# A change to a kernel

A Trainium2 kernel in raw Bass. Each change is traced through the code before it is run; then its result is given, and at the end why.

## The inputs

From the reference program:

~~~python
kernel_name = 'mk_adaln_d1_jaxref_r8_8db4d1'
~~~

The reference program's inputs, by name, type and shape:

~~~text
L0_attn_x: float32 [8, 512, 128]
L0_attn_qkv_w: float32 [384, 128]
L0_attn_qkv_b: float32 [384]
L0_attn_proj_w: float32 [128, 128]
L0_attn_proj_b: float32 [128]
L0_ffn_W_fc: float32 [512, 128]
L0_ffn_W_proj: float32 [128, 512]
L0_c: float32 [8, 128]
L0_wmod: float32 [128, 768]
~~~

## The kernel

This version passes the check below. Parts that the changes do not touch are left out, as marked.

~~~python
import numpy as np
import concourse.bass as bass
from concourse import mybir
from contextlib import ExitStack
F32 = mybir.dt.float32
BF16 = mybir.dt.bfloat16
ALU = mybir.AluOpType
ACT = mybir.ActivationFunctionType
AX = mybir.AxisListType
P = 128
NB, SEQ, D = 8, 512, 128
H, HD = 16, 8
NT = SEQ // P
NF = 4
NPART = 3
FR = NPART * NPART * HD
MR = 2
KX = 128
KS = KX - MR
SCALE = 1.0 / float(np.sqrt(HD))
EPS = 1e-5
MASKED = -1e30
C = 64
NC = SEQ // C
HALVES = 2 * NB
HP = 4
HH = 2 * HP
NP = H // 2
RING = 4
HALF = SEQ // 2
S_BANKS = []
# ... lines 32 to 35 left out
NS_FIRST = len(S_BANKS) // 2 + 1
S_BANKS.insert(NS_FIRST - 1, [(p, 1, 128 * p) for p in range(HP)])
S_SECOND = NS_FIRST - 1
NS = len(S_BANKS)
T_BANKS = [[(p, 0, 0)] for p in range(HP)]
# ... lines 41 to 44 left out
NU = len(T_BANKS)
FIRST_ORDER = sorted(range(NU), key=lambda v: T_BANKS[v][0][0] >= 2)
N_FIRST = sum(bank[0][0] < 2 for bank in T_BANKS)
PLACE_OF = {(p, kb): (v, col) for v, bank in enumerate(T_BANKS) for p, kb, col in bank}
SLOTS = NU * HALVES
PER_BATCH = 2 * NU
S_LEAD = 31
S_START = 22
S_RISE = 2
PV_ORDER = (0, 1, 7, 2, 6, 3, 5, 4)
PV_AFTER = {9: (0, 1, 7), 13: (2, 6)}
PV_LATE = {0: (3, 5), 1: (4,)}
PV_AFTER_FIRST = {14: (0, 1, 7), 16: (2, 6)}
PV_USED = [1] * 4 + [3] * 4 + [5] * 4 + [7] * 4 + [8] * 2
NPV = len(PV_ORDER)
T1, QK, V_ = 0, 1, 3
PROJ, T2, FC, Y_ = 0, 1, 2, 6
SETUP_TASKS = 3
D_TASKS = 7
FEAT_DMAS = 1 + NPART
Q_STORES = NPART
A_AT = {-16: T1, -13: QK, -9: QK + 1, 0: V_}
D_AT = {17: PROJ, 25: T2, 27: FC, 29: FC + 1, 31: FC + 2, 33: FC + 3}
Y_AT = {36: 0, 37: 1, 38: 2, 39: 3}
M_AT = 13
M_SECOND = 3
D_LAST = {17: PROJ, 23: T2, 24: FC, 25: FC + 1, 26: FC + 2, 27: FC + 3}
Y_LAST = {31: 0, 32: 1, 33: 2, 34: 3}
def scores_ahead(u):
    return min(NS * HALVES, -(-(u + 1) * NS // NU) + S_LEAD, S_START + S_RISE * (u + 1))
def bank_at(u):
    n, at = divmod(u, NU)
    return n, at, at if n else FIRST_ORDER[at]
def slot_of(n, v):
    return NU * n + (v if n else FIRST_ORDER.index(v))
def rows_made(n):
    return n + 2
def rows_placed(n):
    return 16 * (n // 2 + n % 2)
def spike_thresholds(beta=0.9, threshold=1.0, steps=5):
    f = np.float32
    def count(bits):
        y = np.array([bits], np.uint32).view(f)[0]
        mem, n = f(0), 0
        for _ in range(steps):
            reset = f(1) if mem - f(threshold) > 0 else f(0)
            mem = f(beta) * mem + y - reset * f(threshold)
            n += bool(mem - f(threshold) > 0)
        return n
# ... lines 94 to 101 left out
def reach(eng, sem, count):
    if count > 0:
        eng.wait_ge(sem, count)
def adaln_kernel(nc, x, wqk, bqk, wv, bv, wo, bo, wfc, wpr, ct, wmod, cosn, sinn, place, out):
# ... lines 106 to 108 left out
    q_scr = nc.dram_tensor("q_scr", (2, NPART, P, SEQ), BF16, kind="Internal").ap()
    k_scr = nc.dram_tensor("k_scr", (2, NPART, P, SEQ), BF16, kind="Internal").ap()
    r_scr = nc.dram_tensor("r_scr", (2, HH, SEQ), F32, kind="Internal").ap()
    g_scr = nc.dram_tensor("g_scr", (3 * NB, P), F32, kind="Internal").ap()
    with ExitStack() as ctx:
        def sb(name, shape, dt=F32):
            return ctx.enter_context(nc.sbuf_tensor(name, shape, dt))
        def pb(name):
            return ctx.enter_context(nc.psum_tensor(name, [P, 512], F32))
        def sem(name):
            return ctx.enter_context(nc.semaphore(name))
# ... lines 120 to 158 left out
        v32 = sb("v32", [P, 2, NC * NP, 32])
        qf = sb("qf", [P, RING, HH, SEQ], BF16)
        kf = sb("kf", [P, RING, HH, SEQ], BF16)
# ... lines 162 to 190 left out
        t_bank = [pb(f"t_bank{k}") for k in range(2)]
# ... lines 192 to 216 left out
        v_cleared = sem("v_cleared")
        v_placed_ones = sem("v_placed_ones")
# ... lines 219 to 225 left out
        var1_done = sem("var1_done")
        eps1_done = sem("eps1_done")
# ... lines 228 to 297 left out
        def before(b, task):
            return SETUP_TASKS + D_TASKS * b + task
        def freed(b, task):
            return 2 + (D_TASKS - 1) * b + task
        @block.sync
        def _(sp):
# ... lines 304 to 315 left out
            def load_x(b):
                reach(sp, xr_done, b - 3)
                reach(sp, xn1_done, b - 3)
                sp.dma_start(xa[:, b % 4], x_t[b]).then_inc(x_loaded[b % 4], 16)
            def store_part(b, qk, j):
                done = (part0_done, part1_done, split_done)[j]
                sp.wait_ge(done, 2 * b + qk + 1)
                reach(sp, feat[(2 * b - 3) % RING], 16 * FEAT_DMAS * ((2 * b - 3) // RING + 1))
                scr, stored_parts = ((q_scr, q_stored), (k_scr, k_stored))[qk]
                sp.dma_start(scr[b % 2, j], parts[:, qk, j, :]).then_inc(stored_parts, 16)
            def spread_queries(n, own=slice(0, HH), done=None):
                b, half = divmod(n, 2)
                heads = slice(HH * half + own.start, HH * half + own.stop)
                many = own.stop - own.start
                done = done or feat[n % RING]
                if n < RING:
                    sp.wait_ge(zeros_made[n], 2)
                sp.wait_ge(q_stored, 16 * Q_STORES * (b + 1))
                reach(sp, t_ready, NU * (n - RING + 1))
                q_rows = q_scr[b % 2].rearrange("i (d h) c -> (i d) h c", h=H)[:, heads]
                sp.dma_start(qf[0:FR, n % RING, own],
                             q_rows.unsqueeze(0).to_broadcast([NPART, NPART * HD, many, SEQ])).then_inc(done, 16)
            def spread_keys(n, own=slice(0, HH), done=None, some=None):
                b, half = divmod(n, 2)
                heads = slice(HH * half + own.start, HH * half + own.stop)
                many = own.stop - own.start
                done = done or feat[n % RING]
                m = HD * NPART
                first, last = (0, NPART) if some is None else some
                sp.wait_ge(k_stored, 16 * (Q_STORES * b + (2 if last < NPART else Q_STORES)))
                for j in range(first, last):
                    k_rows = k_scr[b % 2, j].rearrange("(d h) c -> d h c", h=H)[:, heads]
                    sp.dma_start(kf[m * j:m * (j + 1), n % RING, own],
                                 k_rows.unsqueeze(0).to_broadcast([NPART, HD, many, SEQ])).then_inc(done, 16)
            def spread(n, *some):
                spread_queries(n, *some)
                spread_keys(n, *some)
            def place_first_maxima(pairs):
                sp.wait_ge(m_free, pairs + 1)
                dst = qf[KS:KX, 0, HP * pairs:HP * (pairs + 1)].rearrange("r (p a) c -> r p (a c)", a=2)
                sp.dma_start(dst, mrow[0:MR * 2, :]).then_inc(first_rows[pairs], 16)
            def place_maxima(n):
                sp.wait_ge(m_free, rows_made(n))
                dst = qf[KS:KX, n % RING].rearrange("r (p a) c -> r p (a c)", a=2)
                sp.dma_start(dst, mrow[:, :]).then_inc(maxrow[n % 2], 16)
            def move_outputs(b, half):
                sp.wait_ge(o_free, 2 * b + half + 1)
                reach(sp, on_done, b)
                for j in range(HP):
                    sp.dma_start(den[16 * j:16 * (j + 1), half, :], o_raw[32 * j + 16:32 * j + 32:HD, half, :])\
                        .then_inc(den_moved[half], 16)
                for j in range(HP):
                    to = slice(64 * half + 16 * j, 64 * half + 16 * (j + 1))
                    sp.dma_start(o_t[to, :], o_raw[32 * j:32 * j + 16, half, :]).then_inc(o_moved[half], 16)
            def store_reciprocals(b, half):
                sp.wait_ge(rden_done, 2 * b + half + 1)
                sp.dma_start(r_scr[half].rearrange("h (q c) -> (h q) c", c=64), rden_c[:, half, :])\
                    .then_inc(rden_stored, 16)
            def spread_reciprocals(b, half):
                sp.wait_ge(rden_stored, 16 * (2 * b + half + 1))
                sp.dma_start(rden[64 * half:64 * (half + 1), :],
                             r_scr[half].unsqueeze(1).to_broadcast([HH, HD, SEQ])).then_inc(rden_spread, 16)
            def store_out(b):
                sp.wait_ge(y_done, b + 1)
                sp.dma_start(out_t[b], y_sb).then_inc(stored, 16)
            for qk in range(2):
                for j in range(NPART):
                    store_part(0, qk, j)
            spread(0, slice(0, HH // 2), first_feat)
            spread(0, slice(HH // 2, HH))
            spread(1)
            sp.wait_ge(ones_made, 1)
            for slot in (2, 3):
                sp.wait_ge(zeros_made[slot], 2)
            sp.dma_start(kf[KS:KX].rearrange("r s h c -> r (s h) c"),
                         ones_row[:, :].unsqueeze(1).to_broadcast([MR, RING * HH, SEQ])).then_inc(ones_placed, 16)
            load_x(2)
            sp.wait_ge(gates_out, 1)
            sp.dma_start(g_scr, gate_t[:, :]).then_inc(gates_stored, 16)
            for j in range(NPART):
                store_part(1, 0, j)
            place_first_maxima(0)
            spread_queries(2)
            for j in range(NPART):
                store_part(1, 1, j)
            spread_keys(2)
            place_first_maxima(1)
            for b in range(NB):
                if 0 < b < final:
                    store_part(b + 1, 1, 2)
                    spread_keys(2 * b + 2, some=(2, NPART))
                if b == 0:
                    sp.wait_ge(gates_stored, 16)
                    sp.dma_start(rows[:, :, :, :].rearrange("p w b f -> p (w b f)"),
                                 g_scr.rearrange("r f -> (r f)").unsqueeze(0).to_broadcast([P, 3 * NB * P]))\
                        .then_inc(rows_loaded, 16)
                if b > 0:
                    spread_reciprocals(b - 1, 0)
                    move_outputs(b - 1, 1)
                    store_reciprocals(b - 1, 1)
                    spread_reciprocals(b - 1, 1)
                if b + 3 < NB:
                    load_x(b + 3)
                place_maxima(2 * b + 1)
                if b + 1 < NB:
                    spread(2 * b + 3)
                if b > 1:
                    store_out(b - 2)
                move_outputs(b, 0)
                if b + 2 < NB:
                    for j in range(NPART):
                        store_part(b + 2, 0, j)
                    store_part(b + 2, 1, 0)
                if b + 1 < NB:
                    place_maxima(2 * b + 2)
                store_reciprocals(b, 0)
                if b + 2 < NB:
                    store_part(b + 2, 1, 1)
                    spread_queries(2 * b + 4)
                    spread_keys(2 * b + 4, some=(0, 2))
            spread_reciprocals(final, 0)
            store_out(final - 1)
# ... lines 438 to 443 left out
        def _(pe):
            def by_halves(bank, cols, weights, data, start=True, stop=True):
                for a in range(2):
                    own = slice(C * a, C * (a + 1))
                    last = nc.tensor.matmul(bank[own, cols], weights[:, own], data, start=start, stop=stop)
                return last
            def keep_warm(bank, cols, many=1):
                for _ in range(many):
                    by_halves(bank, slice(0, cols), ident[:, :], cos_sb[:, 0:cols])
            def scores_for_max(k):
                n, unit = divmod(k, NS)
                if k == 0:
                    pe.wait_ge(first_feat, 16 * FEAT_DMAS)
                elif unit == (0 if n else S_SECOND):
                    pe.wait_ge(feat[n % RING], 16 * FEAT_DMAS * (n // RING + 1))
                reach(pe, s_free, k - 2)
                bank, slot = s_bank[k % 3], n % RING
                blocks = S_BANKS[unit]
                for at, (p, i, col) in enumerate(blocks):
                    keys = C * (i + 1)
                    for a in range(2):
                        nc.tensor.matmul(bank[C * a:C * (a + 1), col:col + keys],
                                         qf[0:KS, slot, 2 * p + a, C * i:C * (i + 1)],
                                         kf[0:KS, slot, 2 * p + a, 0:keys], start=at == 0, stop=False)
                for at, (p, i, col) in enumerate(blocks):
                    end = col + C * (i + 1)
                    for a in range(2):
                        last = nc.tensor.matmul(bank[C * a:C * (a + 1), end - C:end], identb[:, C * a:C * (a + 1)],
                                                causal[:, C * a:C * (a + 1)], start=False, stop=at == len(blocks) - 1)
                last.then_inc(s_ready, 1)
            def transpose_first_maxima(pairs):
                pe.wait_ge(mparts_done, pairs + 1)
                reach(pe, m_free, pairs)
                pe.wait_ge(v_placed, 2 * 2)
                for i in range(NC):
                    to = m_bank[0:MR * 2, :].rearrange("m (a q) -> m a q", a=2)[:, :, C * i:C * (i + 1)]
                    last = nc.tensor.transpose(to, mparts_first[pairs][:, i].rearrange("p r h -> p (r h)"), identb[:, :])
                last.then_inc(m_ready, 1)
            def transpose_maxima(n):
                pe.wait_ge(mparts_done, rows_made(n))
                pe.wait_ge(m_free, rows_made(n - 1))
                if n % 2 == 0:
                    pe.wait_ge(a_free, 3 * min(n // 2 + 2, NB))
                else:
                    pe.wait_ge(v_placed, 2 * min((n - 1) // 2 + 2, NB))
                for i in range(NC):
                    to = m_bank[0:MR * HP, :].rearrange("m (a q) -> m a q", a=2)[:, :, C * i:C * (i + 1)]
                    last = nc.tensor.transpose(to, mparts[:, i].rearrange("p r h -> p (r h)"), identb[:, :])
                last.then_inc(m_ready, 1)
# ... lines 493 to 512 left out
            def probs_times_v(n, kb):
# ... lines 514 to 524 left out
                last.then_inc(pv_done, 1)
            def a_task(b, task):
                if task == T1:
                    if b > 1:
                        pe.wait_ge(m_free, rows_made(2 * b - 3))
                    reach(pe, v_placed, 2 * b)
                    pe.wait_ge(xn1_done, b + 1)
                    for t in range(NT):
                        last = nc.tensor.transpose(a_bank[:, P * t:P * (t + 1)], xn1[:, t, :], ident[:, :])
                elif task < V_:
                    i = task - QK
                    alone = b < 2 and i == 1
                    if alone and b == 0:
                        pe.wait_ge(d_free, 1)
                    elif alone:
                        pe.wait_ge(gates_out, 1)
                        pe.wait_ge(a_free, 3 + QK)
                    else:
                        pe.wait_ge(a_free, 3 * b + task)
                    last = by_halves(d_bank if alone else a_bank, slice(0, SEQ), wqk_sb[:, P * i:P * (i + 1)],
                                     hT[:, :])
                else:
                    pe.wait_ge(a_free, 3 * b + (2 if b < 2 else 3))
                    if b > 1:
                        pe.wait_ge(m_free, rows_made(2 * b - 2))
                    for kb in range(NC):
                        for a in range(2):
                            last = nc.tensor.matmul(a_bank[C * a:C * (a + 1), C * kb:C * (kb + 1)],
                                                    hT[:, C * kb:C * (kb + 1)], wv_sb[:, C * a:C * (a + 1)],
                                                    start=True, stop=True)
                last.then_inc(a_ready, 1)
# ... lines 556 to 588 left out
            def modulation():
                pe.wait_ge(c_loaded, 16 * C_LOADS)
                pe.wait_ge(mod_step, 3)
                for j in range(6):
                    last = nc.tensor.matmul(d_bank[:, NB * j:NB * (j + 1)], wmod_sb[:, P * j:P * (j + 1)],
                                            silu_c[:, :], start=True, stop=True)
                last.then_inc(d_ready, 1)
            def values_bias():
                pe.wait_ge(a_free, 3)
                pe.wait_ge(w2_loaded, 16 * W2_LOADS)
                nc.tensor.matmul(d_bank[:, 0:1], wo_sb[:, :], bv_sb[:, :], start=True, stop=True).then_inc(d_ready, 1)
            def gates_out_of_columns():
                pe.wait_ge(mod_step, 9)
                pe.wait_ge(d_free, 2)
                nc.tensor.transpose(d_bank[0:3 * NB, 0:P], gate[:, :, :].rearrange("p w b -> p (w b)"), ident[:, :])\
                    .then_inc(d_ready, 1)
            modulation()
            pe.wait_ge(const_done, 1)
            a_task(0, T1)
            pe.wait_ge(wqk_loaded, 16 * 2)
            a_task(0, QK)
            a_task(0, QK + 1)
            pe.wait_ge(wv_loaded, 16)
            a_task(0, V_)
            values_bias()
            pe.wait_ge(rotary_loaded, 16 * 2)
            keep_warm(t_bank[1], SEQ, 4)
            a_task(1, T1)
            keep_warm(t_bank[1], 256)
            a_task(1, QK)
            gates_out_of_columns()
            a_task(1, QK + 1)
            for k in range(NS_FIRST + 3):
                scores_for_max(k)
                keep_warm(t_bank[1], 160)
                if k == 5:
                    a_task(1, V_)
            transpose_first_maxima(0)
            for k in range(NS_FIRST + 3, scores_ahead(-1)):
                scores_for_max(k)
                keep_warm(t_bank[1], 160)
            pe.wait_ge(ones_placed, 16)
            for u in range(SLOTS):
                n, v = divmod(u, NU)
                b, at = divmod(u, PER_BATCH)
                for k in range(scores_ahead(u - 1), scores_ahead(u)):
                    scores_for_max(k)
                scores_for_exp(u)
                for kb in (PV_AFTER if n else PV_AFTER_FIRST).get(v, ()):
                    probs_times_v(n, kb)
                if n > 0:
                    for kb in PV_LATE.get(v, ()):
                        probs_times_v(n - 1, kb)
                if u == M_SECOND:
                    transpose_first_maxima(1)
                if v == M_AT and n + 1 < HALVES:
                    transpose_maxima(n + 1)
                if at in A_AT and 0 < b < final:
                    a_task(b + 1, A_AT[at])
                if at - PER_BATCH in A_AT and b + 2 < NB:
                    a_task(b + 2, A_AT[at - PER_BATCH])
                steps, products = (D_LAST, Y_LAST) if b == final else (D_AT, {})
                if at in steps and b > 0:
# ... lines 652 to 661 left out
            for i, bank in ((1, last_sums), (0, last_rows)):
# ... lines 663 to 666 left out
                last.then_inc(gathered, 1)
            keep_warm(t_bank[1], 256, 6)
            pe.wait_ge(on_done, NB)
            pe.wait_ge(wo_gated, NB)
# ... lines 671 to 677 left out
            pe.wait_ge(d_free, freed(final - 1, Y_ - 1))
            keep_warm(t_bank[1], 256, 4)
            for part in range(2):
                pe.wait_ge(last_xn, part + 1)
# ... lines 682 to 684 left out
                if part == 0:
                    keep_warm(t_bank[1], 256)
            def last_up(part, i):
                by_halves(last_hidden[part][i], slice(0, HALF), wfc_sb[:, P * i:P * (i + 1)],
                          h2T[:, HALF * part:HALF * (part + 1)]).then_inc(last_fc, 1)
            def last_down(part, i):
                pe.wait_ge(last_sq[part], i + 1)
                for t in (2 * part, 2 * part + 1):
                    cols = slice(P * t, P * (t + 1))
                    last = by_halves(last_results[part], cols, sq[:, i, cols], wpr_sb[:, i, :],
                                     i == 0 and t == 2 * part, i == NF - 1 and t == 2 * part + 1)
                if i == NF - 1:
                    last.then_inc(last_out, 1)
# ... lines 698 to 711 left out
        def _(act):
            def exponentials(u):
                n, _, v = bank_at(u)
                if n > 0:
                    act.wait_ge(pv_done, NPV * (n - 1) + PV_USED[v])
                act.wait_ge(t_ready, u + 1)
                nc.scalar.activation(probs[:, v, :], t_bank[u % 2][:, :], ACT.Exp, scale=SCALE).then_inc(e_done, 1)
            def first_maxima_out(pairs):
                act.wait_ge(m_ready, pairs + 1)
                if pairs:
                    act.wait_ge(first_rows[0], 16)
                nc.scalar.copy(mrow[0:MR * 2, :], m_bank[0:MR * 2, :]).then_inc(m_free, 1)
            def maxima_out(n):
                act.wait_ge(m_ready, rows_made(n))
                if n == 1:
                    act.wait_ge(first_rows[1], 16)
                else:
                    act.wait_ge(maxrow[(n - 1) % 2], rows_placed(n - 1))
                nc.scalar.copy(mrow[:, :], m_bank[0:MR * HP, :]).then_inc(m_free, 1)
            def modulate1(b):
                act.wait_ge(a_ready, 4 * b + T1 + 1)
                nc.scalar.activation(hT[:, :], a_bank[:, :], ACT.Identity, bias=mod[:, 0, b:b + 1],
                                     scale=mod[:, 1, b:b + 1]).then_inc(a_free, 1)
            def place_values(b):
                act.wait_ge(a_ready, 4 * b + V_ + 1)
                reach(act, pv_done, 2 * NPV * (b - 1))
                if b == 0:
                    act.wait_ge(v_placed_ones, 1)
                for a in range(2):
                    own = slice(C * a, C * (a + 1))
                    nc.scalar.copy(v32[own, b % 2, :, HD * a:HD * (a + 1)],
                                   a_bank[own, :].rearrange("k (g d) -> k g d", d=HD)).then_inc(v_placed, 1)
            def outputs(n):
                b, half = divmod(n, 2)
                act.wait_ge(pv_done, NPV * (n + 1))
                reach(act, o_moved[half], 16 * HP * b)
                reach(act, den_moved[half], 16 * HP * b)
                nc.scalar.copy(o_raw[:, half, :], o_bank[:, :]).then_inc(o_free, 1)
            def modulate2(b):
                act.wait_ge(d_ready, before(b, T2) + 1)
                nc.scalar.activation(h2T[:, :], d_bank[:, :], ACT.Identity, bias=mod[:, 3, b:b + 1],
                                     scale=mod[:, 4, b:b + 1]).then_inc(d_free, 1)
            def hidden(b, i):
                act.wait_ge(d_ready, before(b, FC + i) + 1)
                bank = late_hidden[i] if b == final - 1 else d_bank
                nc.scalar.activation(relu[:, i, :], bank[:, :], ACT.Relu).then_inc(d_free, 1)
            def square(b, i):
                act.wait_ge(d_free, freed(b, FC + i))
                act.wait_ge(d_ready, before(b, PROJ))
                nc.scalar.activation(sq[:, i, :], relu[:, i, :], ACT.Square).then_inc(sq_done, 1)
            def take_part(b, qk, j):
                reach(act, (q_stored, k_stored)[qk], 16 * Q_STORES * b)
                src, ready, done = ((whole, whole_done, part0_done), (rest, rest_done, part1_done))[j]
                act.wait_ge(ready, 2 * b + qk + 1)
                nc.scalar.copy(parts[:, qk, j, :], src[:, qk, :]).then_inc(done, 1)
            def clear(slot, features):
                nothing = probs[64:P, 0, 0:1].to_broadcast([64, HH * SEQ // 2])
                nc.scalar.copy(features[64:P, slot].rearrange("r h c -> r (h c)").bitcast(F32), nothing)\
                    .then_inc(zeros_made[slot], 1)
            act.wait_ge(zero_made, 1)
            clear(1, qf)
            act.wait_ge(c_loaded, 16 * C_LOADS)
            nc.scalar.activation(silu_e[:, :], ct_sb[:, :], ACT.Exp, scale=-1.0).then_inc(silu_exp, 1)
            clear(1, kf)
            clear(2, qf)
            clear(2, kf)
            act.wait_ge(mod_step, 3 + 2)
            modulate1(0)
            for j in range(2):
                take_part(0, 0, j)
            place_values(0)
            clear(3, qf)
            clear(3, kf)
            modulate1(1)
            act.wait_ge(d_ready, SETUP_TASKS)
            nc.scalar.copy(gate_t[:, :], d_bank[0:3 * NB, 0:P]).then_inc(gates_out, 1)
            take_part(1, 0, 0)
            place_values(1)
            take_part(1, 0, 1)
            first_maxima_out(0)
            for j in range(2):
                take_part(1, 1, j)
            TAKE_AT = {-9: (0, 0), -7: (0, 1), -5: (1, 0), -3: (1, 1)}
            RELU_AT = {28: 0, 30: 1, 32: 2, 34: 3}
            SQUARE_AT = {29: 0, 35: 3}
            RELU_LAST = {26: 0, 27: 1, 28: 2, 29: 3}
            SQUARE_LAST = {26: 0, 27: 1, 28: 2, 29: 3}
            for u in range(SLOTS):
                n, v = divmod(u, NU)
                b, at = divmod(u, PER_BATCH)
                relus, squares = (RELU_LAST, SQUARE_LAST) if b == final else (RELU_AT, SQUARE_AT)
                if v == M_AT + 1 and at in relus and b > 0:
                    hidden(b - 1, relus[at])
                if u == M_SECOND + 1:
                    first_maxima_out(1)
                if v == M_AT + 1 and n + 1 < HALVES:
                    maxima_out(n + 1)
                if v == 3 and n > 0:
                    outputs(n - 1)
                if at == 1 and 0 < b < final:
                    place_values(b + 1)
                if at - PER_BATCH == -14 and b + 2 < NB:
                    modulate1(b + 2)
                if at == (24 if b == final else 26) and b > 0:
                    modulate2(b - 1)
# ... lines 817 to 821 left out
                if at - PER_BATCH in TAKE_AT and b + 2 < NB:
                    take_part(b + 2, *TAKE_AT[at - PER_BATCH])
            outputs(HALVES - 1)
            for part in range(2):
                cols = slice(HALF * part, HALF * (part + 1))
                act.wait_ge(last_t2, part + 1)
                nc.scalar.activation(h2T[:, cols], last_turned[part][:, cols], ACT.Identity, bias=mod[:, 3, final:NB],
                                     scale=mod[:, 4, final:NB]).then_inc(last_h2, 1)
            for part in range(2):
                cols = slice(HALF * part, HALF * (part + 1))
                for i in range(NF):
                    act.wait_ge(last_fc, NF * part + i + 1)
                    nc.scalar.activation(relu[:, i, cols], last_hidden[part][i][:, 0:HALF], ACT.Relu)\
                        .then_inc(last_relu, 1)
                    if part:
                        act.wait_ge(last_relu, NF + i + 1)
                        nc.scalar.activation(sq[:, i, cols], relu[:, i, cols], ACT.Square).then_inc(last_sq[1], 1)
        @block.vector
        def _(dve):
            def maxima(k):
                n, unit = divmod(k, NS)
                if unit == 0 and n > 1:
                    dve.wait_ge(mparts_done, rows_made(n - 2))
                dve.wait_ge(s_ready, k + 1)
                bank, own = s_bank[k % 3], negmax[:, n % 2]
                blocks = S_BANKS[unit]
                for i in sorted({i for _, i, _ in blocks}):
                    same = [(p, col) for p, j, col in blocks if j == i]
                    (p, col), w = same[0], C * (i + 1)
                    cols = bank[:, col:col + w * len(same)].rearrange("q (p k) -> q p k", k=w)
                    last = nc.vector.tensor_reduce(own[:, i, p:p + len(same)], cols, AX.X, ALU.max, negate=True)
                last.then_inc(s_free, 1)
            def statistics(src, stats, step):
                for t in range(NT):
                    last = nc.vector.bn_stats(stats[:, t, :], src[:, t, :])
                last.then_inc(step, 1)
            def variances(b, stats, mv, step, var_done):
                dve.wait_ge(step, b + 1)
                for t in range(NT):
                    last = nc.vector.bn_aggr(mv[:, t, :], stats[:, t, :])
                last.then_inc(var_done, 1)
            def normalise(src, mv, rs, dst, done):
                for t in range(NT):
                    last = nc.vector.tensor_scalar(dst[:, t, :], src[:, t, :], mv[:, t, 0:1], rs[:, t:t + 1],
                                                   ALU.subtract, ALU.mult)
                last.then_inc(done, 1)
            def statistics1(b):
                dve.wait_ge(x_loaded[b % 4], 16 * (b // 4 + 1))
                statistics(xa[:, b % 4], st1, stat_step)
                variances(b, st1, mv1, stat_step, var1_done)
            def normalise1(b):
                dve.wait_ge(rs1_done, b + 1)
                reach(dve, a_ready, 4 * (b - 1) + T1 + 1)
                normalise(xa[:, b % 4], mv1, rs1, xn1, xn1_done)
            def rotary(b, qk, step, bank=a_bank):
                dve.wait_ge(a_ready, 4 * b + QK + qk + 1)
                reach(dve, whole_done if step == 0 else split_done, 2 * (b - 1) + qk + 1)
                to, of, dst, table = ((slice(0, P), slice(0, P), rot_c, cos_sb),
                                      (slice(0, 64), slice(64, P), rot_s, sin_sb),
                                      (slice(64, P), slice(0, 64), rot_s, sin_sb))[step]
                nc.vector.scalar_tensor_tensor(dst[to, qk, :], bank[of, :], bqk_sb[of, qk:qk + 1], table[of, :],
                                               ALU.add, ALU.mult).then_inc(rotated if step < 2 else a_free, 1)
            def reciprocals(b, half):
                dve.wait_ge(den_moved[half], 16 * HP * (b + 1))
                reach(dve, rden_stored, 16 * (2 * b + half - 1))
                nc.vector.reciprocal(rden_c[:, half, :], den[:, half, :]).then_inc(rden_done, 1)
            def residual1(b):
                dve.wait_ge(d_ready, before(b, PROJ) + 1)
                dve.wait_ge(xr_done, b + 1)
                reach(dve, y_done, b)
                nc.vector.tensor_tensor(x1[:, :, :], d_bank_t, xr[:, :, :], ALU.add).then_inc(x1_done, 1)
            def statistics2(b):
                dve.wait_ge(x1_done, b + 1)
                statistics(x1, st2, stat2_step)
                variances(b, st2, mv2, stat2_step, var2_done)
            def normalise2(b):
                dve.wait_ge(rs2_done, b + 1)
                normalise(x1, mv2, rs2, xn2, xn2_done)
            def square(b, i):
                dve.wait_ge(d_free, freed(b, FC + i))
                dve.wait_ge(d_ready, before(b, PROJ))
                nc.vector.tensor_tensor(sq[:, i, :], relu[:, i, :], relu[:, i, :], ALU.mult).then_inc(sq_done, 1)
            def spikes(b, i):
                if i == 0:
                    reach(dve, stored, 16 * b)
                    dve.wait_ge(d_ready, before(b, Y_) + 1)
                    nc.vector.tensor_scalar(count[:, 0, :], d_bank[:, :], theta[0], None, ALU.is_gt)\
                        .then_inc(count_step, 1)
                    return
                dve.wait_ge(count_step, 4 * b + i)
                nc.vector.scalar_tensor_tensor(count[:, i % 2, :], d_bank[:, :], theta[i],
                                               count[:, (i - 1) % 2, :], ALU.is_gt, ALU.add)\
                    .then_inc(count_step if i < 4 else d_free, 1)
            def gated_spikes(b):
                dve.wait_ge(d_free, freed(b, Y_))
                dve.wait_ge(rows_loaded, 16)
                nc.vector.scalar_tensor_tensor(
                    y_sb, count[:, 0, :].rearrange("p (t d) -> p t d", d=D), 0.2,
                    rows[:, 2, b:b + 1, :].to_broadcast([P, NT, D]), ALU.mult, ALU.mult).then_inc(ffn_done, 1)
            def silu():
                dve.wait_ge(silu_exp, 1)
                nc.vector.tensor_scalar_add(silu_r[:, :], silu_e[:, :], 1.0).then_inc(mod_step, 1)
                dve.wait_ge(mod_step, 1)
                nc.vector.reciprocal(silu_e[:, :], silu_r[:, :]).then_inc(mod_step, 1)
                dve.wait_ge(mod_step, 2)
                nc.vector.tensor_tensor(silu_c[:, :], ct_sb[:, :], silu_e[:, :], ALU.mult).then_inc(mod_step, 1)
            def modulation():
                dve.wait_ge(d_ready, 1)
                nc.vector.tensor_copy(mod[:, :, :].rearrange("p j b -> p (j b)"), d_bank[:, 0:6 * NB])\
                    .then_inc(d_free, 1)
                dve.wait_ge(d_free, 1)
                for j in (1, 4):
                    nc.vector.tensor_scalar_add(mod[:, j, :], mod[:, j, :], 1.0).then_inc(mod_step, 1)
            def gates():
                for n, j in enumerate((2, 5)):
                    nc.vector.tensor_scalar(sign[:, n, :], mod[:, j, :], 0.0, 2.0, ALU.is_ge, ALU.mult)
                    last = nc.vector.scalar_tensor_tensor(big[:, n, :], mod[:, j, :], -1.0, mod[:, j, :],
                                                          ALU.mult, ALU.max)
                last.then_inc(mod_step, 1)
                dve.wait_ge(mod_step, 6)
                nc.vector.tensor_scalar_max(big[:, :, :], big[:, :, :], 0.25).then_inc(mod_step, 1)
                dve.wait_ge(mod_step, 7)
                for n in range(2):
                    last = nc.vector.scalar_tensor_tensor(gate[:, 2 * n, :], sign[:, n, :], -1.0, big[:, n, :],
                                                          ALU.add, ALU.mult)
                last.then_inc(mod_step, 1)
                dve.wait_ge(d_ready, 2)
                dve.wait_ge(w2_loaded, 16 * W2_LOADS)
                nc.vector.tensor_tensor(bo_all[:, :], d_bank[:, 0:1], bo_sb[:, :], ALU.add).then_inc(d_free, 1)
                dve.wait_ge(mod_step, 8)
                dve.wait_ge(d_free, 2)
                nc.vector.tensor_scalar(gate[:, 1, :], gate[:, 0, :], bo_all[:, 0:1], None, ALU.mult)\
                    .then_inc(mod_step, 1)
            def first_k_parts():
                dve.wait_ge(a_free, 3)
                dve.wait_ge(whole_done, 1)
                nc.vector.tensor_tensor(whole[:, 1, :], rot_c[:, 1, :], rot_s[:, 1, :], ALU.add)\
                    .then_inc(whole_done, 1)
                dve.wait_ge(whole_done, 2)
                dve.wait_ge(part0_done, 1)
                nc.vector.tensor_copy(parts[:, 1, 0, :], whole[:, 1, :]).then_inc(part0_done, 1)
                dve.wait_ge(part0_done, 2)
                dve.wait_ge(rest_done, 1)
                nc.vector.tensor_tensor(rest[:, 1, :], whole[:, 1, :], parts[:, 1, 0, :], ALU.subtract)\
                    .then_inc(rest_done, 1)
                dve.wait_ge(rest_done, 2)
                dve.wait_ge(part1_done, 1)
                nc.vector.tensor_copy(parts[:, 1, 1, :], rest[:, 1, :]).then_inc(part1_done, 1)
                dve.wait_ge(part1_done, 2)
                dve.wait_ge(split_done, 1)
                nc.vector.tensor_tensor(parts[:, 1, 2, :], rest[:, 1, :], parts[:, 1, 1, :], ALU.subtract)\
                    .then_inc(split_done, 1)
            nc.vector.memset(probs[64:P, 0, 0:1], 0.0).then_inc(zero_made, 1)
            for features in (qf, kf):
                nc.vector.memset(features[64:P, 0].rearrange("r h c -> r (h c)").bitcast(F32), 0.0)\
                    .then_inc(zeros_made[0], 1)
            silu()
            statistics1(0)
            modulation()
            normalise1(0)
            dve.wait_ge(wqk_loaded, 16 * 2)
            dve.wait_ge(rotary_loaded, 16 * 2)
            for step in range(3):
                rotary(0, 0, step)
            for step in range(3):
                rotary(0, 1, step, bank=d_bank)
            first_k_parts()
            statistics1(1)
            normalise1(1)
            gates()
            for step in range(3):
                rotary(1, 0, step)
            for k in range(NS_FIRST):
                maxima(k)
            for step in range(3):
                rotary(1, 1, step, bank=d_bank)
            for k in range(NS_FIRST, scores_ahead(-1)):
                maxima(k)
            ROTARY_AT = {-12: (0, 0), -11: (0, 1), -10: (0, 2), -8: (1, 0), -7: (1, 1), -6: (1, 2)}
            SPIKES_AT = {46: (0, 1), 48: (2,), 50: (3, 4)}
            SQUARE_AT = {32: 1, 34: 2}
            for u in range(SLOTS):
                b, at = divmod(u, PER_BATCH)
                if b + 2 < NB:
                    if at == 0:
                        statistics1(b + 2)
                    if at == 3:
                        normalise1(b + 2)
                    if at - PER_BATCH in ROTARY_AT:
                        rotary(b + 2, *ROTARY_AT[at - PER_BATCH])
                if at == NU + 13:
                    reciprocals(b, 0)
                if b > 0:
                    if at == (8 if b == final else 9):
                        reciprocals(b - 1, 1)
# ... lines 1017 to 1024 left out
                if b > 1:
# ... lines 1026 to 1028 left out
                    if at + PER_BATCH == 51:
                        gated_spikes(b - 2)
                for k in range(scores_ahead(u - 1), scores_ahead(u)):
                    maxima(k)
            for i in range(4):
                spikes(final - 1, i)
# ... lines 1035 to 1060 left out
            def last_normalise(part):
                _, t2 = parts_of[part]
                dve.wait_ge(last_dev, part + 1)
                for t in (2 * part, 2 * part + 1):
                    last = nc.vector.tensor_scalar(xn2[:, t, :], x1_last[:, t, :], mv2[:, t, 0:1], rs2[:, t:t + 1],
                                                   ALU.subtract, ALU.mult)
                last.then_inc(last_xn, 1)
            def last_square(i):
                dve.wait_ge(last_relu, i + 1)
                nc.vector.tensor_tensor(sq[:, i, 0:HALF], relu[:, i, 0:HALF], relu[:, i, 0:HALF], ALU.mult)\
                    .then_inc(last_sq[0], 1)
# ... lines 1072 to 1099 left out
        def _(pool):
            def split_first_maxima(pairs):
                pool.wait_ge(s_free, (NS_FIRST, NS)[pairs])
                own = slice(2 * pairs, 2 * pairs + 2)
                own_parts = mparts_first[pairs]
                nc.gpsimd.tensor_copy(own_parts[:, :, 0, :], negmax[:, 0, :, own]).then_inc(mhigh_done, 1)
                pool.wait_ge(mhigh_done, pairs + 1)
                nc.gpsimd.tensor_tensor(own_parts[:, :, 1, :], negmax[:, 0, :, own], own_parts[:, :, 0, :],
                                        ALU.subtract).then_inc(mparts_done, 1)
            def split_maxima(n):
                pool.wait_ge(s_free, NS * (n + 1))
                pool.wait_ge(m_ready, rows_made(n - 1))
                nc.gpsimd.tensor_copy(mparts[:, :, 0, :], negmax[:, n % 2]).then_inc(mhigh_done, 1)
                pool.wait_ge(mhigh_done, rows_made(n))
                nc.gpsimd.tensor_tensor(mparts[:, :, 1, :], negmax[:, n % 2], mparts[:, :, 0, :],
                                        ALU.subtract).then_inc(mparts_done, 1)
            def inverse_deviation(b, mv, ve, rs, var_done, eps_done, done):
                pool.wait_ge(var_done, b + 1)
                nc.gpsimd.tensor_scalar(ve[:, :], mv[:, :, 1], EPS, 1.0, ALU.add, ALU.mult).then_inc(eps_done, 1)
                pool.wait_ge(eps_done, b + 1)
                nc.gpsimd.tensor_tensor(rs[:, :], ve[:, :], minus_half[:, :], ALU.pow).then_inc(done, 1)
            def deviation1(b):
                reach(pool, xn1_done, b)
                inverse_deviation(b, mv1, ve1, rs1, var1_done, eps1_done, rs1_done)
            def deviation2(b):
                reach(pool, xn2_done, b)
                inverse_deviation(b, mv2, ve2, rs2, var2_done, eps2_done, rs2_done)
            def rotary_sum(b, qk):
                pool.wait_ge(a_free, 3 * b + QK + qk + 1)
                nc.gpsimd.tensor_tensor(whole[:, qk, :], rot_c[:, qk, :], rot_s[:, qk, :], ALU.add)\
                    .then_inc(whole_done, 1)
            def left(b, qk, j):
                if j == 1:
                    pool.wait_ge(part0_done, 2 * b + qk + 1)
                    nc.gpsimd.tensor_tensor(rest[:, qk, :], whole[:, qk, :], parts[:, qk, 0, :], ALU.subtract)\
                        .then_inc(rest_done, 1)
                else:
                    pool.wait_ge(part1_done, 2 * b + qk + 1)
                    nc.gpsimd.tensor_tensor(parts[:, qk, 2, :], rest[:, qk, :], parts[:, qk, 1, :],
                                            ALU.subtract).then_inc(split_done, 1)
            def residual_in(b):
                pool.wait_ge(x_loaded[b % 4], 16 * (b // 4 + 1))
                reach(pool, x1_done, b)
                nc.gpsimd.tensor_tensor(xr[:, :, :], xa[:, b % 4], rows[:, 1, b:b + 1, :].to_broadcast([P, NT, D]),
                                        ALU.add).then_inc(xr_done, 1)
            def gate_projection(b):
                if b > 1:
                    pool.wait_ge(d_ready, before(b - 2, PROJ) + 1)
                nc.gpsimd.tensor_tensor(wo_g[:, b % 2, :], wo_sb[:, :], rows[:, 0, b, :], ALU.mult)\
                    .then_inc(wo_gated, 1)
            def normalise_outputs(b):
                for half in range(2):
                    pool.wait_ge(o_moved[half], 16 * HP * (b + 1))
                pool.wait_ge(rden_spread, 32 * (b + 1))
                if b > 0:
                    pool.wait_ge(d_ready, before(b - 1, PROJ) + 1)
                nc.gpsimd.tensor_tensor(o_n[:, :], o_t[:, :], rden[:, :], ALU.mult).then_inc(on_done, 1)
            def residual_out(b):
                pool.wait_ge(ffn_done, b + 1)
                nc.gpsimd.tensor_tensor(y_sb, y_sb, x1[:, :, :], ALU.add).then_inc(y_done, 1)
            nc.gpsimd.memset(v32[:, :, :, :], 0.0).then_inc(v_cleared, 1)
            nc.gpsimd.memset(ident[:, :], 0.0)
            nc.gpsimd.memset(identb[:, :], 0.0)
            nc.gpsimd.memset(causal[:, :], 0.0)
            nc.gpsimd.memset(causal_t[:, :], 0.0)
            nc.gpsimd.memset(ones_row[:, :], 1.0).then_inc(ones_made, 1)
            nc.gpsimd.memset(minus_half[:, :], -0.5).then_inc(const_step, 1)
            pool.wait_ge(const_step, 1)
            for tile in (ident, identb):
                nc.gpsimd.affine_select(out=tile[:, :], in_=tile[:, :], pattern=[[-1, P]], fill=1.0,
                                        compare_op=ALU.not_equal, base=0, channel_multiplier=1)
            nc.gpsimd.affine_select(out=causal_t[:, :], in_=causal_t[:, :], pattern=[[1, P]], fill=MASKED,
                                    compare_op=ALU.is_ge, base=0, channel_multiplier=-1)
            nc.gpsimd.affine_select(out=causal[:, :], in_=causal[:, :], pattern=[[-1, P]], fill=MASKED,
                                    compare_op=ALU.is_ge, base=0, channel_multiplier=1).then_inc(const_done, 1)
            deviation1(0)
            pool.wait_ge(xn1_done, 1)
            pool.wait_ge(v_cleared, 1)
            for a in range(2):
                ones = v32[:, :, :, 16 + HD * a:16 + HD * (a + 1)].rearrange("p k g d -> p (k g) d")
                nc.gpsimd.memset(ones, 1.0).then_inc(v_cleared, 1)
                pool.wait_ge(v_cleared, 2 + a)
                last = nc.gpsimd.affine_select(out=ones, in_=ones, pattern=[[0, 2 * NC * NP], [0, HD]], fill=0.0,
                                               compare_op=ALU.is_ge, base=(C - 1, -C)[a],
                                               channel_multiplier=(-1, 1)[a])
            last.then_inc(v_placed_ones, 1)
            rotary_sum(0, 0)
            left(0, 0, 1)
            left(0, 0, 2)
            deviation1(1)
            for qk in range(2):
                rotary_sum(1, qk)
                left(1, qk, 1)
                left(1, qk, 2)
                split_first_maxima(qk)
            for b in range(NB):
                if b + 2 < NB:
                    deviation1(b + 2)
                split_maxima(2 * b + 1)
                pool.wait_ge(rows_loaded, 16)
                if b > 0:
                    normalise_outputs(b - 1)
                if b > 1:
                    residual_out(b - 2)
                residual_in(b)
                gate_projection(b)
                if b > 0:
                    deviation2(b - 1)
                if b + 2 < NB:
                    rotary_sum(b + 2, 0)
                if b + 1 < NB:
                    split_maxima(2 * b + 2)
                if b + 2 < NB:
# ... lines 1213 to 1216 left out
                    left(b + 2, 1, 2)
            pool.wait_ge(o_moved[0], 16 * HP * NB)
            pool.wait_ge(rden_spread, 32 * final + 16)
            pool.wait_ge(d_ready, before(final - 1, PROJ) + 1)
            nc.gpsimd.tensor_tensor(o_n[0:64, :], o_t[0:64, :], rden[0:64, :], ALU.mult).then_inc(on_done, 1)
            for part in range(2):
                t2 = slice(2 * part, 2 * part + 2)
                pool.wait_ge(last_var, part + 1)
                nc.gpsimd.tensor_scalar(ve2[:, t2], mv2[:, t2, 1], EPS, 1.0, ALU.add, ALU.mult).then_inc(last_eps, 1)
                pool.wait_ge(last_eps, part + 1)
                nc.gpsimd.tensor_tensor(rs2[:, t2], ve2[:, t2], minus_half[:, t2], ALU.pow).then_inc(last_dev, 1)
            residual_out(final - 1)
def kernel(L0_attn_x, L0_attn_qkv_w, L0_attn_qkv_b, L0_attn_proj_w, L0_attn_proj_b, L0_ffn_W_fc,
# ... lines 1230 to 1233 left out
    qkv_w, qkv_b = np.asarray(L0_attn_qkv_w), np.asarray(L0_attn_qkv_b)
    by_feature = np.arange(D).reshape(H, HD).T.reshape(-1)
    p = np.arange(D)
    half, j, a, d = p // 64, p // 16 % 4, p // 8 % 2, p % 8
    by_place = (8 * half + 2 * j + a) * HD + d
    by_parity = ((2 * (p // 8 % 8) + p // 64) * HD + d)
    source, source_sum = np.zeros((2, P, P), np.float32)
    second = half == 1
# ... lines 1242 to 1244 left out
    pos = np.arange(SEQ, dtype=np.float32)
    freqs = (np.float32(1.0) / np.float32(10000.0) ** (np.arange(HD // 2, dtype=np.float32) / np.float32(HD // 2)))
    angles = freqs[(np.arange(D) // H) % (HD // 2)][:, None].astype(np.float32) * pos[None, :]
    signs = np.where(np.arange(D) < D // 2, 1.0, -1.0).astype(np.float32)[:, None]
    arrays = {
# ... lines 1250 to 1265 left out
    args = [nc.dram_tensor(f"in_{name}", v.shape, F32, kind="ExternalInput").ap() for name, v in arrays.items()]
    args.append(nc.dram_tensor("out_y", (NB, SEQ, D), F32, kind="ExternalOutput").ap())
# ... lines 1268 to 1271 left out
~~~

## The check

Each version is built for the chip and then run in the instruction-level simulator with its race detector on. The run must end, and the outputs must be finite and agree with the reference within bounds. A version can fail by a data race, a semaphore race, a deadlock, NaN or inf, wrong values, a read of memory that it has not written, or a refusal by the build. The simulator fills memory that was never written with NaN and refuses most reads of bytes that still belong to an earlier tile. The race detector takes semaphore waits and drains, with what follows from them, as order. Queue order serves between TensorE's matmuls and transposes, except in the row-tile case below; on another engine it does not order a compute instruction's write after an earlier compute instruction's read, whatever the distance. It also counts as data races, when nothing orders them, two engines on one PSUM bank and 32-partition quadrant, reads included; two matmuls from different row tiles of one tiling mode into one bank and quadrant; and two Pool instructions in which different Q7 cores both read or both write the same 16 partitions, the cores being counted from each operand's start partition. A wait on an engine's compute instruction covers its earlier compute instructions. Most reads of SBUF or PSUM bytes last written under another tensor's name are refused, padding included.

## Change 1, to the kernel above

~~~diff
--- before.py
+++ after.py
@@ -392,13 +392,11 @@
             load_x(2)
             sp.wait_ge(gates_out, 1)
             sp.dma_start(g_scr, gate_t[:, :]).then_inc(gates_stored, 16)
-            for j in range(NPART):
-                store_part(1, 0, j)
+            for qk in range(2):
+                for j in range(NPART):
+                    store_part(1, qk, j)
             place_first_maxima(0)
-            spread_queries(2)
-            for j in range(NPART):
-                store_part(1, 1, j)
-            spread_keys(2)
+            spread(2)
             place_first_maxima(1)
             for b in range(NB):
                 if 0 < b < final:
@@ -612,17 +610,16 @@
             a_task(0, V_)
             values_bias()
             pe.wait_ge(rotary_loaded, 16 * 2)
-            keep_warm(t_bank[1], SEQ, 4)
             a_task(1, T1)
             keep_warm(t_bank[1], 256)
             a_task(1, QK)
             gates_out_of_columns()
             a_task(1, QK + 1)
+            a_task(1, V_)
+            keep_warm(t_bank[1], 256, 2)
             for k in range(NS_FIRST + 3):
                 scores_for_max(k)
                 keep_warm(t_bank[1], 160)
-                if k == 5:
-                    a_task(1, V_)
             transpose_first_maxima(0)
             for k in range(NS_FIRST + 3, scores_ahead(-1)):
                 scores_for_max(k)
@@ -736,7 +733,7 @@
                 act.wait_ge(a_ready, 4 * b + V_ + 1)
                 reach(act, pv_done, 2 * NPV * (b - 1))
                 if b == 0:
-                    act.wait_ge(v_placed_ones, 1)
+                    act.wait_ge(v_placed_ones, 2)
                 for a in range(2):
                     own = slice(C * a, C * (a + 1))
                     nc.scalar.copy(v32[own, b % 2, :, HD * a:HD * (a + 1)],
@@ -777,20 +774,20 @@
             clear(2, kf)
             act.wait_ge(mod_step, 3 + 2)
             modulate1(0)
-            for j in range(2):
-                take_part(0, 0, j)
+            take_part(0, 0, 0)
             place_values(0)
+            take_part(0, 0, 1)
+            modulate1(1)
             clear(3, qf)
-            clear(3, kf)
-            modulate1(1)
             act.wait_ge(d_ready, SETUP_TASKS)
             nc.scalar.copy(gate_t[:, :], d_bank[0:3 * NB, 0:P]).then_inc(gates_out, 1)
+            clear(3, kf)
             take_part(1, 0, 0)
             place_values(1)
             take_part(1, 0, 1)
-            first_maxima_out(0)
             for j in range(2):
                 take_part(1, 1, j)
+            first_maxima_out(0)
             TAKE_AT = {-9: (0, 0), -7: (0, 1), -5: (1, 0), -3: (1, 1)}
             RELU_AT = {28: 0, 30: 1, 32: 2, 34: 3}
             SQUARE_AT = {29: 0, 35: 3}
@@ -932,7 +929,7 @@
                 dve.wait_ge(d_free, 1)
                 for j in (1, 4):
                     nc.vector.tensor_scalar_add(mod[:, j, :], mod[:, j, :], 1.0).then_inc(mod_step, 1)
-            def gates():
+            def gate_sizes():
                 for n, j in enumerate((2, 5)):
                     nc.vector.tensor_scalar(sign[:, n, :], mod[:, j, :], 0.0, 2.0, ALU.is_ge, ALU.mult)
                     last = nc.vector.scalar_tensor_tensor(big[:, n, :], mod[:, j, :], -1.0, mod[:, j, :],
@@ -945,6 +942,7 @@
                     last = nc.vector.scalar_tensor_tensor(gate[:, 2 * n, :], sign[:, n, :], -1.0, big[:, n, :],
                                                           ALU.add, ALU.mult)
                 last.then_inc(mod_step, 1)
+            def gates():
                 dve.wait_ge(d_ready, 2)
                 dve.wait_ge(w2_loaded, 16 * W2_LOADS)
                 nc.vector.tensor_tensor(bo_all[:, :], d_bank[:, 0:1], bo_sb[:, :], ALU.add).then_inc(d_free, 1)
@@ -979,6 +977,9 @@
             statistics1(0)
             modulation()
             normalise1(0)
+            statistics1(1)
+            gate_sizes()
+            normalise1(1)
             dve.wait_ge(wqk_loaded, 16 * 2)
             dve.wait_ge(rotary_loaded, 16 * 2)
             for step in range(3):
@@ -986,16 +987,12 @@
             for step in range(3):
                 rotary(0, 1, step, bank=d_bank)
             first_k_parts()
-            statistics1(1)
-            normalise1(1)
             gates()
             for step in range(3):
                 rotary(1, 0, step)
-            for k in range(NS_FIRST):
-                maxima(k)
             for step in range(3):
                 rotary(1, 1, step, bank=d_bank)
-            for k in range(NS_FIRST, scores_ahead(-1)):
+            for k in range(scores_ahead(-1)):
                 maxima(k)
             ROTARY_AT = {-12: (0, 0), -11: (0, 1), -10: (0, 2), -8: (1, 0), -7: (1, 1), -6: (1, 2)}
             SPIKES_AT = {46: (0, 1), 48: (2,), 50: (3, 4)}
@@ -1176,22 +1173,19 @@
             pool.wait_ge(xn1_done, 1)
             pool.wait_ge(v_cleared, 1)
             for a in range(2):
-                ones = v32[:, :, :, 16 + HD * a:16 + HD * (a + 1)].rearrange("p k g d -> p (k g) d")
-                nc.gpsimd.memset(ones, 1.0).then_inc(v_cleared, 1)
-                pool.wait_ge(v_cleared, 2 + a)
-                last = nc.gpsimd.affine_select(out=ones, in_=ones, pattern=[[0, 2 * NC * NP], [0, HD]], fill=0.0,
-                                               compare_op=ALU.is_ge, base=(C - 1, -C)[a],
-                                               channel_multiplier=(-1, 1)[a])
-            last.then_inc(v_placed_ones, 1)
+                ones = v32[C * a:C * (a + 1), :, :, 16 + HD * a:16 + HD * (a + 1)].rearrange("p k g d -> p (k g) d")
+                nc.gpsimd.memset(ones, 1.0).then_inc(v_placed_ones, 1)
+                pool.wait_ge(v_placed_ones, a + 1)
+            deviation1(1)
             rotary_sum(0, 0)
             left(0, 0, 1)
             left(0, 0, 2)
-            deviation1(1)
             for qk in range(2):
                 rotary_sum(1, qk)
                 left(1, qk, 1)
                 left(1, qk, 2)
-                split_first_maxima(qk)
+            for pairs in range(2):
+                split_first_maxima(pairs)
             for b in range(NB):
                 if b + 2 < NB:
                     deviation1(b + 2)
~~~

### Trace

1. Hunks in order.
- SP: all six `store_part(1, qk, j)` run before `place_first_maxima(0)`, then `spread(2)`. Touches `parts`, `q_scr[1]`, `k_scr[1]`, `qf`/`kf` slot 2.
- PE: `keep_warm(t_bank[1], SEQ, 4)` removed; `a_task(1, V_)` moves before the scores; one more `keep_warm`. Touches `t_bank[1]`, `a_bank`, `a_ready`.
- ACT `place_values(0)`: waits for `v_placed_ones` 2 instead of 1.
- ACT setup: `place_values(0)` before `take_part(0, 0, 1)`; `modulate1(1)` earlier; `clear(3, kf)` after the gate copy; `first_maxima_out(0)` after both `take_part(1, 1, j)`.
- DVE: `gates` split; `statistics1(1)`, `gate_sizes()`, `normalise1(1)` before the first rotary; all 22 first maxima after `rotary(1, 1, ...)`.
- Pool: ones in `v32` by two half-partition memsets; `deviation1(1)` before `rotary_sum(0, 0)`; both `split_first_maxima` after both `left` groups.

2. SP order. Does `place_first_maxima(0)` now wait on something behind itself? It needs `m_free` 1. The stores before it need `part0_done`, `part1_done` and `split_done` at 4. Count 4 of `part0_done` is ACT `take_part(1, 1, 0)`, which needs `whole_done` 4, from Pool `rotary_sum(1, 1)`, which needs `a_free` 6, from DVE `rotary(1, 1, 2)`. ACT runs both takes before `first_maxima_out(0)`, and Pool runs `left(1, 1, 2)` before `split_first_maxima(0)`. The takes wait for `q_stored` or `k_stored` 48, reached by batch 0's stores at the head of SP. None of these needs m_free, so the chain moves forward.

3. `spread(2)` needs `zeros_made[2]` 2, which SP has already waited for, and `q_stored` 96 and `k_stored` 96, both behind SP's own earlier stores. It is issued after `place_first_maxima(0)`. PE needs `feat[2]` only when k reaches 2*NS. `scores_ahead(-1)` is 22, and the loop grows by 2 per u. Whatever PE blocks on there, SP needs only `m_free` 1 to issue `spread(2)`, and that comes from setup. For `place_first_maxima(1)`, `m_free` 2 comes from u == 4 on ACT, after PE's transpose at u == 3, which waits for `mparts_done` 2 and `m_free` 1. ACT's `first_rows[0]` 16 is already issued by SP. No cycle is found.

4. SP's wait `zeros_made[slot]` 2 for slot 3 now depends on the gate copy, since `clear(3, kf)` follows `act.wait_ge(d_ready, SETUP_TASKS)`. That count 3 comes from `gates_out_of_columns`, which needs `mod_step` 9 (DVE `gates`, after `first_k_parts`) and PE past `a_task(1, QK)`, which needs `a_free` 4 from `modulate1(1)`, earlier on ACT. `first_k_parts` needs ACT's `take_part(0, 0, 1)`, also earlier, and Pool. No SP action past the batch 0 stores is needed.

5. Removed warm-up. Did it initialise `t_bank[1]` columns 256 to 511, which `exponentials` reads whole? The second unit is `FIRST_ORDER[1]`, bank `(1, 0, 0)`: key block 0, which all 512 queries attend to. The remaining banks hold, per pair, 448+64, 384+128 and 320+192 columns, and 256+256 for key block 4; that matches 18 banks in `PV_USED`. `scores_for_exp` is left out, but a whole-bank unit does not need the warm-up's bytes. The remaining warm-ups follow `pe.wait_ge(rotary_loaded, 16 * 2)` and `const_done`.

6. `a_task(1, V_)` early: it waits `a_free` 3+2 = 5. Counts: `modulate1(0)` 1, `rotary(0,0,2)` 2, `rotary(0,1,2)` 3, `modulate1(1)` 4, `rotary(1,0,2)` 5. Can another increment stand in? `modulate1(1)` needs `a_ready` 5, which PE gives only after `values_bias` waited for 3; `rotary(1, 0)` needs `a_ready` 6, behind `a_free` 4. So 5 means `a_bank` has been read. `rotary(1, 1)` reads `d_bank`, another bank. The counts stay fixed at 7 for QK+1 and 8 for V_, which `place_values(1)` waits for. The later transpose into `m_bank` waits for `v_placed` 4.

7. ACT `modulate1(1)` rewrites `hT`; `a_ready` 5 lies after PE's V_ of batch 0, closing that overwrite. `place_values(0)` needs `a_ready` 4; V_ of batch 0 needs only `a_free` 2, `wv_loaded` and earlier tasks. `take_part(0, 0, 1)` behind it needs Pool's `rest_done` 1, which needs `part0_done` 1 from the take before it. The clears read `probs[64:P, 0, 0:1]`, later overwritten by `exponentials`. ACT queue order alone would not serve, but `pe.wait_ge(ones_placed, 16)` stands before the exponent scores and SP's `ones_placed` DMA waited for `zeros_made[3]` 2, so `t_ready` carries the order.

8. DVE: does `statistics1(1)` overwrite `st1` or `mv1` too soon? `normalise1(0)` waited for `rs1_done` 1, which follows `var1_done` 1, so `st1` has been read and Pool has read `mv1`. The `bn_aggr` writes wait for `stat_step` 2, an increment later than `normalise1(0)` on DVE, so its reads of `mv1` are covered. The Trainium skill's VectorE page warns that the DRAIN does not make a same-engine read-after-write safe; this wait is explicit. `normalise1(1)` needs `rs1_done` 2 and `a_ready` 1, so batch 0's transposes have read `xn1`.

9. `gate_sizes`: `mod_step` is 5 after `modulation`, then 6, 7, 8, with waits at 6 and 7 inside. `gates` still waits for 8 before reading `gate[:, 0, :]`, then gives 9. `d_free` 1 was waited for before `mod` is read. ACT's wait for 5 still means both additions.

10. `normalise1(1)` blocks DVE until Pool's `deviation1(1)`. Pool reaches it after `xn1_done` 1 and the two memsets, with nothing from rotary. `deviation1(1)` rewrites `rs1` after `reach(pool, xn1_done, 1)`. The initial x loads are in lines left out; the wait is on the same semaphore as earlier.

11. Memsets: a = 0 sets partitions 0–63, columns 16–23; a = 1 sets 64–127, columns 24–31. The removed selects kept p ≤ 63 and p ≥ 64 for those columns and filled the rest with 0.0; now the rest is zero from the `v32` clear. The same values result, and the slice merges k (step 64*32) with g (step 32).

12. Pool cores: the memset at start partition 64 puts cores 0–3 on partitions the clear served with cores 4–7. The Trainium skill's GPSIMD page says consecutive Pool instructions are no barrier between cores. The clear is closed by `pool.wait_ge(v_cleared, 1)`; each memset is followed by `pool.wait_ge(v_placed_ones, a + 1)`. Both increments come from Pool in order, and ACT's wait for 2 covers both.

13. Rotary and maxima: `rotary(1, 1)` waits `whole_done` 2 and `split_done` 2, so `rot_c[:, 1]` and `rot_s[:, 1]` have been read by `first_k_parts`. Pool's `left(1, 1, 2)` overwrites `parts[:, 1, 2]` after `part1_done` 4, behind `k_stored` 48. PE can run three score units before DVE starts maxima and then stalls on `s_free`; of PE, DVE's `rotary(1, 1)` needs only `a_ready` 7, issued before any score.

14. Weighing: no fault was met. The riskiest new access is the offset memset of `v32[64:128]`, closed by the `v_cleared` and `v_placed_ones` waits; next is V_ into `a_bank`, closed by `pe.wait_ge(a_free, 3 * b + (2 if b < 2 else 3))`. The forecast is that the run ends with matching values.

Verdict before the run: it passes the check (chance of passing: 86 in 100).

### Result

The version passed the check. It also gave the right result on a Trainium2 chip.

## Why change 1 passed

A near version failed with a data race:

~~~text
RaceCondition: Serialization hazard (Pool instruction with Q7 core 0 writing SBUF partitions 64-79 then Pool instruction with Q7 core 4 writing SBUF partitions 64-79): the earlier instruction is Pool instruction #20 and engine Pool is only synchronized with Pool instructions through #18 when the current instruction issues; two Q7 cores both reading, or both writing, the same 16 SBUF partitions at the same time can corrupt data and hang the Pool engine (seen on trn2 hardware). Make the Pool engine wait for the earlier instruction's completion before it issues the current one.
Earlier instruction:
[cut]
~~~

From that version to this one:

~~~diff
--- before.py
+++ after.py
@@ -1176,4 +1176,5 @@
                 ones = v32[C * a:C * (a + 1), :, :, 16 + HD * a:16 + HD * (a + 1)].rearrange("p k g d -> p (k g) d")
                 nc.gpsimd.memset(ones, 1.0).then_inc(v_placed_ones, 1)
+                pool.wait_ge(v_placed_ones, a + 1)
             deviation1(1)
             rotary_sum(0, 0)
~~~

The easiest place to break was the new half-partition memset on `v32[C * a:C * (a + 1), ...]`. With a = 1 the operand starts at partition 64, so Q7 core 0 writes partitions 64–79. Pool instructions whose operands start at partition 0 write those partitions with core 4.

The rule comes from the message and the check: two Pool instructions in which different cores write the same 16 partitions are a hazard unless Pool waits for the earlier one's completion. The Trainium skill's GPSIMD page agrees that consecutive Pool instructions are no barrier.

Before the memset, `pool.wait_ge(v_cleared, 1)` covers the clear of `v32`. After it, `pool.wait_ge(v_placed_ones, a + 1)` holds Pool until the a = 1 memset has completed.

The near version differs only by lacking that second line. Its message names an earlier instruction #20 with core 0 writing partitions 64–79, then one with core 4 writing the same partitions, and Pool synchronized only through #18. The earlier one is likely the a = 1 memset, and the later likely the `ve1` write that opens `deviation1(1)`; the message is cut before any name. The waits of `deviation1(1)`, `xn1_done` 1 and `var1_done` 2, do not wait for that memset.

The trace in hindsight. The forecast was right. Step 12 decided it: it counted the cores from start partition 64, and quoted both the wait before and the wait after the memset. It named only the clear as the other party. The pair that the near version exposes lies on the other side, with the Pool instruction that follows, likely in `deviation1(1)`; the quoted `v_placed_ones` wait closes that too. Step 5 leans on the left-out `scores_for_exp` and on `T_BANKS` lines left out, and step 10 on the left-out initial x loads. The passing run settles, for the check, the doubts about the removed warm-up and about the reordered setup queues ending.

To carry over. When a Pool operand's start partition moves from 0 to 64, recount the Q7 cores against the Pool instructions on both sides, and look for a completion wait before and after the moved instruction.
